# Regrouping the PSUM banks of the hand-synchronised decay-GNN kernel: two alternating transpose banks and one accumulator bank per row-tile parity

A Trainium2 kernel in raw Bass, reviewed for correctness before it was run.

## The reference

~~~python
import numpy as np
import jax
import jax.numpy as jnp
def _softmax(x, axis=-1):
    return jax.nn.softmax(x, axis=axis)
def _gelu(x):
    return jax.nn.gelu(x, approximate=True)
def _silu(x):
    return jax.nn.silu(x)
def _sigmoid(x):
    return jax.nn.sigmoid(x)
def _layernorm(x, axis=-1, eps=1e-05):
    m = jnp.mean(x, axis=axis, keepdims=True)
    v = jnp.var(x, axis=axis, keepdims=True)
    return (x - m) / jnp.sqrt(v + eps)
def _scatter_add(tgt, idx, src, axis=0):
    return tgt.at[idx].add(src)
def _segment_sum(src, seg, n):
    return jax.ops.segment_sum(src, seg, n)
kernel_name = 'mk_adj_resnorm_d1_adj_r2_58db30'
def setup_inputs(seed: int=0):
    np.random.seed(seed)
    _w = jnp.asarray
    def _rec_inputs():
        import jax
        import jax.numpy as jnp
        _gk = jax.random.key(seed)
        x = -9.806e-05 + 1 * jax.random.normal(jax.random.fold_in(_gk, 1), (4096, 64), jnp.float32)
        _w = (1.0 + jnp.arange(4096, dtype=jnp.float32)) ** (-0.5)
        _w = _w / _w.mean()
        _pij = jnp.clip(0.00390625 * _w[:, None] * _w[None, :], 0.0, 1.0)
        _a = jax.random.uniform(jax.random.fold_in(_gk, 2), (4096, 4096)) < _pij
        _af = _a.astype(jnp.float32)
        adj = _af
        return (x, adj)
    x, adj = _rec_inputs()
    def _L0_gnn_setup():
        import jax, jax.numpy as jnp
        import numpy as np
        N, D_IN, D_OUT = (4096, 64, 64)
        MAX_NEIGH = 100
        DECAY = 0.5
        key = jax.random.key(seed)
        k1, k2, k3, k4 = jax.random.split(key, 4)
        stdv = 1.0 / np.sqrt(D_OUT)
        inputs = {'input': jax.random.normal(k1, (N, D_IN), dtype=jnp.float32), 'adj': jax.random.randint(k2, (N, N), 0, 2).astype(jnp.float32), 'weight': jax.random.uniform(k3, (D_IN, D_OUT), minval=-stdv, maxval=stdv, dtype=jnp.float32), 'bias': jax.random.uniform(k4, (D_OUT,), minval=-stdv, maxval=stdv, dtype=jnp.float32)}
        return inputs
    _L0_gnn_all = _L0_gnn_setup()
    _L0_gnn_in = {k: v for k, v in _L0_gnn_all.items() if k in ('weight', 'bias')}
    del _L0_gnn_all
    return {'x': x, 'adj': adj, 'L0_gnn_weight': _L0_gnn_in['weight'], 'L0_gnn_bias': _L0_gnn_in['bias']}
def reference(x, adj, L0_gnn_weight, L0_gnn_bias):
    import jax
    import jax.numpy as jnp
    def _L0_gnn_ref(input, adj, weight, bias):
        import jax, jax.numpy as jnp
        import numpy as np
        N, D_IN, D_OUT = (4096, 64, 64)
        MAX_NEIGH = 100
        DECAY = 0.5
        support = input @ weight
        mask = (adj != 0).astype(support.dtype)
        rank = jnp.cumsum(mask, axis=1)
        deg = rank[:, -1:]
        k = jnp.minimum(deg, float(MAX_NEIGH))
        pos = rank - (deg - k)
        w = mask * jnp.where(pos > 0, DECAY ** (k - pos), 0.0)
        out = w @ support + bias
        return out
    x = _layernorm(x + _L0_gnn_ref(x, adj, L0_gnn_weight, L0_gnn_bias), axis=-1)
    return x
_drawn_inputs = setup_inputs
def setup_inputs(seed=0):
    import zlib
    import numpy as np
    out = dict(_drawn_inputs(seed))
    spreads = {}
    factors = {}
    for name, (base, spread) in spreads.items():
        noise = np.random.default_rng([zlib.crc32(name.encode()), seed]).standard_normal(out[name].shape)
        drawn = base * np.exp(spread * noise) if base else spread * noise
        out[name] = jnp.asarray(drawn.astype(out[name].dtype))
    for name, factor in factors.items():
        out[name] = (out[name] * factor).astype(out[name].dtype)
    return out
~~~

## The kernel before

This version failed with a data race:

~~~text
PsumBankConflict: PSUM bank conflict (core 0): DVE READ(sum_ps) and the earlier PE WRITE(sum_ps) both use PSUM bank 7, partitions 0-31, and nothing orders them: the earlier instruction is PE instruction #196 and engine DVE is only synchronized with PE instructions through #172. Two engines may not access one 2048-byte PSUM bank within the same 32-partition quadrant at the same time, reads included and whether or not their bytes overlap (here partitions 0-127 on PE and 0-127 on DVE): the bank is one single-ported RAM per partition and the hardware does not arbitrate. On trn2 the NEFF runs to completion and NRT reports TRAINIUM_NC_ERROR_TYPE_PSUM_COLLISION (NRT_EXEC_COMPLETED_WITH_ERR, code 1004), a colliding read can return corrupted data and a colliding Activation or DVE write is mostly dropped; measured for every pairing of a PE write, an Activation read or write and a DVE read or write in one block, clean across quadrants and across banks. Order the two with a semaphore wait, or put them on different banks. (neuron-cc's scheduler fences such pairs, in a pass concourse does not run; Tile serializes the accesses to each PSUM bank.)
Prior Instruction I-637 :  PE Matmult out=[dt.float32@sum_ps_set+192:[[512, 128], [1, 192]]] in=[dt.bfloat16@parts_set+2496:[[6336, 128], [1, 192]], dt.bfloat16@weights2_set+768:[[896, 128], [1, 128]]] start_tensor_calc=False stop_tensor_calc=False tile_size=(128, 128) tile_position=(0, 0)  update:S[multiplied]++1
[cut]
~~~

~~~python
import concourse.bass as bass
from concourse import mybir
from contextlib import ExitStack
def gnn_decay_resnorm_kernel(nc: bass.Bass, x: bass.AP, adj: bass.AP, weight: bass.AP, bias: bass.AP, out: bass.AP):
    fp32, bf16, i16 = mybir.dt.float32, mybir.dt.bfloat16, mybir.dt.int16
    ALU = mybir.AluOpType
    ACT = mybir.ActivationFunctionType
    AX = mybir.AxisListType
    P = 128
    N, D = x.shape
    MAX_NEIGH = 100
    EPS = 1e-5
    LSB = 128
    REAL, CARRY, ONES = P - 2, P - 2, P - 1
    NB = -(-N // REAL)
    PAD = NB * REAL
    TILES = N // P
    U = 4
    GROUPS = TILES // U
    CHUNK = [7, 7, 7, 6, 6]
    CH0 = [0, 7, 14, 21, 27]
    K = len(CHUNK)
    CW = max(CHUNK) * P
    TR_BANK = [0, 1, 2, 0, 1]
    BY_DVE = (1, 3)
    RING = 4
    LAG = 3
    ABOVE = -LSB
    TAG = 2 ** 14
    SELF = TAG - LSB
    SCALE = 2.0 ** (127 - MAX_NEIGH)
    ONE0 = LSB * (MAX_NEIGH + 1) - TAG - (ABOVE * (REAL - 1) + SELF + ABOVE)
    assert sum(CHUNK) == NB and ONE0 == -28 * LSB
    x_rows = x.rearrange("(t p) d -> p t d", p=P)
    out_rows = out.rearrange("(t p) d -> p t d", p=P)
    ctx = ExitStack()
    with ctx:
        def sb(name, shape, dt):
            return ctx.enter_context(nc.sbuf_tensor(name, shape, dt))
        def pb(name, shape, dt):
            return ctx.enter_context(nc.psum_tensor(name, shape, dt))
        def sem(name):
            return ctx.enter_context(nc.semaphore(name))
        adj_sb = [sb(f"adj_sb{u}", [P, PAD], fp32) for u in range(U)]
        marks = [sb(f"marks{u}", [P, NB, P], bf16) for u in range(U)]
        marksT = [sb(f"marksT{n}", [P, CW], bf16) for n in range(RING)]
        weights = [sb(f"weights{n}", [P, CW], i16) for n in range(RING)]
        h64 = sb("h64", [P, NB, 64], bf16)
        h32 = sb("h32", [P, NB, 32], bf16)
        h16 = sb("h16", [P, NB, 16], bf16)
        h8 = sb("h8", [P, NB, 8], bf16)
        block_sum = sb("block_sum", [P, NB], fp32)
        c128 = sb("c128", [P, NB - 1], fp32)
        x_sb = sb("x_sb", [P, TILES, D], fp32)
        xT = sb("xT", [D, PAD], fp32)
        w_sb = sb("w_sb", [D, D], fp32)
        bias_sb = sb("bias_sb", [P, D], fp32)
        xb = sb("xb", [P, TILES, D], fp32)
        support = sb("support", [P, NB, D], fp32)
        rest = sb("rest", [P, NB, D], fp32)
        parts = sb("parts", [P, NB, 3, D], bf16)
        ident_f = sb("ident_f", [P, P], fp32)
        ident = sb("ident", [P, P], bf16)
        rule_f = sb("rule_f", [P, P], fp32)
        rule = sb("rule", [P, P], bf16)
        z = sb("z", [P, U, D], fp32)
        zx = sb("zx", [P, U, D], fp32)
        stats = sb("stats", [P, U, 6], fp32)
        mv = sb("mv", [P, U, 2], fp32)
        veps = sb("veps", [P, U], fp32)
        rstd = sb("rstd", [P, U], fp32)
        mhalf = sb("mhalf", [P, U], fp32)
        eps = sb("eps", [P, U], fp32)
        zeros = sb("zeros", [P, NB], fp32)
        ones = sb("ones", [P, NB], fp32)
        y = sb("y", [P, 2, U, D], fp32)
        tr_ps = [pb(f"tr_ps{n}", [P, 1024], bf16) for n in range(3)]
        bits_ps = pb("bits_ps", [P, 2, 1024], fp32)
        sum_ps = pb("sum_ps", [P, 512], fp32)
        flat_ps = bits_ps[:, :, :].rearrange("p a b -> p (a b)")
        sums = [sum_ps[:, h * 3 * D:(h + 1) * 3 * D] for h in range(2)]
        adj_in = [sem(f"adj_in{u}") for u in range(U)]
        x_in, w_in, bias_in, out_done = sem("x_in"), sem("w_in"), sem("bias_in"), sem("out_done")
        pool_step = sem("pool_step")
        consts = sem("consts")
        support_T = sem("support_T")
        xT_done = sem("xT_done")
        support_out = sem("support_out")
        split = sem("split")
        reset = sem("reset")
        masked = sem("masked")
        halved = sem("halved")
        carried = sem("carried")
        transposed = sem("transposed")
        marksT_act, marksT_dve = sem("marksT_act"), sem("marksT_dve")
        counted = sem("counted")
        weighed = sem("weighed")
        multiplied = sem("multiplied")
        summed = sem("summed")
        added = sem("added")
        bn1, bn2 = sem("bn1"), sem("bn2")
        norm = sem("norm")
        HSTEPS, NSTEPS = 5, 4
        block = ctx.enter_context(nc.Block())
        def act_copies(k):
            return len([n for n in range(k) if n not in BY_DVE])
        def dve_copies(k):
            return k - act_copies(k)
        def wait_marksT(eng, g, u, k):
            t = g * U + u
            if k in BY_DVE:
                eng.wait_ge(marksT_dve, t * dve_copies(K) + dve_copies(k + 1))
            else:
                eng.wait_ge(marksT_act, t * act_copies(K) + act_copies(k + 1))
        def back(g, u, k, lag):
            s = u * K + k - lag
            return g + s // (U * K), s // K % U, s % K
        @block.sync
        def _(sp):
            def load(g, u, first):
                if not first:
                    sp.wait_ge(masked, 2 * ((g - 1) * U + u + 1))
                sp.dma_start(adj_sb[u][:, 0:N], adj[bass.ds((g * U + u) * P, P), :]).then_inc(adj_in[u], 16)
            def store(g, half):
                sp.wait_ge(norm, NSTEPS * (g + 1))
                sp.dma_start(out_rows[:, bass.ds(g * U, U), :], y[:, half]).then_inc(out_done, 16)
            sp.dma_start(x_sb[:], x_rows).then_inc(x_in, 16)
            sp.dma_start(w_sb[:], weight).then_inc(w_in, 16)
            sp.dma_start(bias_sb[:], bias.rearrange("(o d) -> o d", o=1).broadcast_to([P, D])).then_inc(bias_in, 16)
            for u in range(U):
                load(0, u, True)
            for u in range(U):
                load(1, u, False)
            with sp.Fori(1, GROUPS // 2) as h:
                for i in range(2):
                    for u in range(U):
                        load(h * 2 + i, u, False)
                    store(h * 2 + i - 2, i)
            for i in range(2):
                store(GROUPS - 2 + i, i)
            sp.wait_ge(out_done, 16 * GROUPS)
        @block.gpsimd
        def _(pool):
            gp = nc.gpsimd
            n_step = [0]
            def step(ins):
                n_step[0] += 1
                ins.then_inc(pool_step, 1)
            def wait_steps():
                pool.wait_ge(pool_step, n_step[0])
            step(gp.memset(ident_f[:], 0.0))
            step(gp.iota(rule_f[:], pattern=[[-LSB, P]], base=ONE0, channel_multiplier=0,
                         allow_small_or_imprecise_dtypes=True))
            step(gp.memset(xT[:, N:PAD], 0.0))
            wait_steps()
            step(gp.affine_select(out=ident_f[:], in_=ident_f[:], compare_op=ALU.not_equal, fill=1.0, base=0,
                                  pattern=[[-1, P]], channel_multiplier=1))
            step(gp.affine_select(out=rule_f[:], in_=rule_f[:], compare_op=ALU.is_ge, fill=float(ABOVE), base=-ONES,
                                  pattern=[[0, P]], channel_multiplier=1))
            wait_steps()
            step(gp.affine_select(out=rule_f[:], in_=rule_f[:], compare_op=ALU.is_gt, fill=0.0, base=0,
                                  pattern=[[-1, P]], channel_multiplier=1))
            step(gp.tensor_copy(ident[:], ident_f[:]))
            wait_steps()
            step(gp.affine_select(out=rule_f[:], in_=rule_f[:], compare_op=ALU.not_equal, fill=float(SELF), base=0,
                                  pattern=[[-1, P]], channel_multiplier=1))
            wait_steps()
            step(gp.memset(rule_f[:, REAL:P], 0.0))
            wait_steps()
            gp.tensor_copy(rule[:], rule_f[:]).then_inc(consts, 1)
            for u in range(U):
                gp.memset(adj_sb[u][:, N:PAD], 0.0).then_inc(consts, 1)
                gp.memset(marks[u][:, :, CARRY:P], 1.0).then_inc(consts, 1)
            gp.memset(c128[:], float(P)).then_inc(consts, 1)
            gp.memset(parts[:], 0.0).then_inc(consts, 1)
            step(gp.memset(mhalf[:], -0.5))
            step(gp.memset(eps[:], EPS))
            step(gp.memset(zeros[:], 0.0))
            step(gp.memset(ones[:], 1.0))
            pool.wait_ge(consts, 2 * U + 3)
            R = REAL
            pool.wait_ge(support_out, 2)
            gp.tensor_copy(parts[0:R, :, 0, :], support[0:R]).then_inc(split, 1)
            pool.wait_ge(split, 1)
            gp.tensor_tensor(rest[0:R], support[0:R], parts[0:R, :, 0, :], ALU.subtract).then_inc(split, 1)
            pool.wait_ge(split, 2)
            gp.tensor_copy(parts[0:R, :, 1, :], rest[0:R]).then_inc(split, 1)
            pool.wait_ge(split, 3)
            gp.tensor_tensor(rest[0:R], rest[0:R], parts[0:R, :, 1, :], ALU.subtract).then_inc(split, 1)
            pool.wait_ge(split, 4)
            gp.tensor_copy(parts[0:R, :, 2, :], rest[0:R]).then_inc(split, 1)
            pool.wait_ge(x_in, 16)
            pool.wait_ge(bias_in, 16)
            step(gp.tensor_tensor(xb[:], x_sb[:], bias_sb[:, None, :].broadcast_to([P, TILES, D]), ALU.add))
            wait_steps()
            def normalise(g, half, first):
                pool.wait_ge(summed, U * (g + 1))
                gp.tensor_tensor(zx[:], z[:], xb[:, bass.ds(g * U, U), :], ALU.add).then_inc(added, 1)
                pool.wait_ge(bn2, U * (g + 1))
                gp.tensor_tensor(veps[:], mv[:, :, 1], eps[:], ALU.add).then_inc(norm, 1)
                pool.wait_ge(norm, NSTEPS * g + 1)
                gp.tensor_tensor(rstd[:], veps[:], mhalf[:], ALU.pow).then_inc(norm, 1)
                if not first:
                    pool.wait_ge(out_done, 16 * (g - 1))
                gp.tensor_tensor(y[:, half], zx[:], mv[:, :, 0:1].broadcast_to([P, U, D]),
                                 ALU.subtract).then_inc(norm, 1)
                pool.wait_ge(norm, NSTEPS * g + 3)
                gp.tensor_tensor(y[:, half], y[:, half], rstd[:, :, None].broadcast_to([P, U, D]),
                                 ALU.mult).then_inc(norm, 1)
            def reset_carries(g):
                for u in range(U):
                    pool.wait_ge(transposed, K * (g * U + u + 1))
                    gp.tensor_tensor(marks[u][:, :, CARRY], zeros[:], ones[:], ALU.add).then_inc(reset, 1)
            reset_carries(0)
            normalise(0, 0, True)
            reset_carries(1)
            normalise(1, 1, True)
            with pool.Fori(1, GROUPS // 2) as h:
                for i in range(2):
                    reset_carries(h * 2 + i)
                    normalise(h * 2 + i, i, False)
        @block.tensor
        def _(pe):
            mm = nc.tensor.matmul
            pe.wait_ge(consts, 2 * U + 3)
            pe.wait_ge(x_in, 16)
            for h in range(2):
                if h:
                    pe.wait_ge(xT_done, h)
                for n in range(TILES // 2):
                    last = nc.tensor.transpose(flat_ps[0:D, n * P:(n + 1) * P], x_sb[:, h * TILES // 2 + n, :],
                                               ident_f[:])
                last.then_inc(support_T, 1)
            pe.wait_ge(w_in, 16)
            pe.wait_ge(xT_done, 2)
            for b in range(NB):
                dst = flat_ps[0:REAL, b * D:(b + 1) * D] if b < NB - 1 else sum_ps[0:REAL, 0:D]
                last = mm(dst, xT[:, b * REAL:(b + 1) * REAL], w_sb[:], start=True, stop=True)
            last.then_inc(support_T, 1)
            def transposes(g, u, k, first):
                if k == 0:
                    pe.wait_ge(carried, g * U + u + 1)
                before = [n for n in range(u * K + k) if TR_BANK[n % K] == TR_BANK[k]]
                if before:
                    wait_marksT(pe, g, before[-1] // K, before[-1] % K)
                elif not first:
                    wait_marksT(pe, g - 1, U - 1, max(n for n in range(K) if TR_BANK[n] == TR_BANK[k]))
                for n in range(CHUNK[k]):
                    last = nc.tensor.transpose(tr_ps[TR_BANK[k]][:, n * P:(n + 1) * P],
                                               marks[u][:, CH0[k] + n, :], ident[:])
                last.then_inc(transposed, 1)
            def count(g, u, k, first):
                s = u * K + k
                wait_marksT(pe, g, u, k)
                if s >= 2 or not first:
                    pe.wait_ge(weighed, g * (U * K) + s - 1)
                else:
                    pe.wait_ge(support_out, 2)
                for c in range(0, CHUNK[k] * P, 512):
                    e = min(c + 512, CHUNK[k] * P)
                    last = mm(bits_ps[:, s % 2, c:e], rule[:], marksT[s % RING][:, c:e], start=True, stop=True)
                last.then_inc(counted, 1)
            def product(g, u, k, first):
                s = u * K + k
                pe.wait_ge(weighed, g * (U * K) + s + 1)
                if k == 0:
                    if u >= 2 or not first:
                        pe.wait_ge(summed, g * U + u - 1)
                    elif u == 0:
                        pe.wait_ge(split, 5)
                w = weights[s % RING][:].bitcast(bf16)
                for n in range(CHUNK[k]):
                    b = CH0[k] + n
                    last = mm(sums[u % 2], w[:, n * P:(n + 1) * P], parts[:, b].rearrange("p a d -> p (a d)"),
                              start=(b == 0), stop=(b == NB - 1))
                last.then_inc(multiplied, 1)
            def group(g, first):
                for u in range(U):
                    for k in range(K):
                        s = u * K + k
                        transposes(g, u, k, first)
                        for fn, lag in ((count, 1), (product, LAG)):
                            if s >= lag or not first:
                                fn(*back(g, u, k, lag), first and s >= lag)
            group(0, True)
            with pe.Fori(1, GROUPS) as g:
                group(g, False)
            for d in range(LAG):
                if d < 1:
                    count(GROUPS - 1, U - 1, K - 1, False)
                product(*back(GROUPS - 1, U - 1, K - 1, LAG - 1 - d), False)
        @block.scalar
        def _(act):
            H = N // 2
            for h in range(2):
                act.wait_ge(support_T, h + 1)
                nc.scalar.copy(xT[:, h * H:(h + 1) * H], flat_ps[0:D, 0:H]).then_inc(xT_done, 1)
            act.wait_ge(support_T, 3)
            nc.scalar.mul(support[0:REAL, 0:NB - 1, :].rearrange("p b d -> p (b d)"),
                          flat_ps[0:REAL, 0:(NB - 1) * D], SCALE).then_inc(support_out, 1)
            nc.scalar.mul(support[0:REAL, NB - 1, :], sum_ps[0:REAL, 0:D], SCALE).then_inc(support_out, 1)
            def copy_marks(g, u, k, first):
                s = u * K + k
                act.wait_ge(transposed, g * (U * K) + s + 1)
                if s >= RING or not first:
                    act.wait_ge(counted, g * (U * K) + s + 1 - RING)
                c = CHUNK[k] * P
                nc.scalar.copy(marksT[s % RING][:, 0:c].bitcast(fp32),
                               tr_ps[TR_BANK[k]][:, 0:c].bitcast(fp32)).then_inc(marksT_act, 1)
            def weigh(g, u, k, first):
                s = u * K + k
                act.wait_ge(counted, g * (U * K) + s + 1)
                if s >= RING or not first:
                    act.wait_ge(multiplied, g * (U * K) + s + 1 - RING)
                c = CHUNK[k] * P
                nc.scalar.activation(weights[s % RING][:, 0:c], bits_ps[:, s % 2, 0:c],
                                     ACT.Relu).then_inc(weighed, 1)
            def group(g, first):
                for u in range(U):
                    for k in range(K):
                        if k not in BY_DVE:
                            copy_marks(g, u, k, first)
                        s = u * K + k
                        if s >= 1 or not first:
                            weigh(*back(g, u, k, 1), first and s >= 1)
            group(0, True)
            with act.Fori(1, GROUPS) as g:
                group(g, False)
            weigh(GROUPS - 1, U - 1, K - 1, False)
        @block.vector
        def _(dve):
            v = nc.vector
            HALF = NB // 2 + 1
            def mark(g, u, part, first):
                lo, hi = (0, HALF) if part == 0 else (HALF, NB)
                if part == 0:
                    dve.wait_ge(adj_in[u], 16 * (g + 1))
                    if not first:
                        dve.wait_ge(reset, (g - 1) * U + u + 1)
                v.tensor_scalar(marks[u][:, lo:hi, 0:REAL],
                                adj_sb[u][:, lo * REAL:hi * REAL].rearrange("p (b c) -> p b c", c=REAL),
                                0.0, 1.0, ALU.not_equal, ALU.add).then_inc(masked, 1)
            def block_sums(g, u, steps):
                t = g * U + u
                src = [marks[u], h64, h32, h16]
                dst = [h64, h32, h16, h8]
                for n in steps:
                    if n == 0:
                        dve.wait_ge(masked, 2 * t + 2)
                    else:
                        dve.wait_ge(halved, HSTEPS * t + n)
                    if n < 4:
                        w = 64 >> n
                        v.tensor_tensor(dst[n][:, :, :], src[n][:, :, 0:w], src[n][:, :, w:2 * w],
                                        ALU.add).then_inc(halved, 1)
                    elif n == 4:
                        v.tensor_reduce(block_sum[:], h8[:, :, :], AX.X, ALU.add).then_inc(halved, 1)
                    else:
                        v.tensor_tensor_scan(marks[u][:, NB - 2::-1, CARRY], block_sum[:, NB - 1:0:-1], c128[:],
                                             1.0, ALU.add, ALU.subtract).then_inc(carried, 1)
            def copy_marks(g, u, k, first):
                s = u * K + k
                dve.wait_ge(transposed, g * (U * K) + s + 1)
                if s >= RING or not first:
                    dve.wait_ge(counted, g * (U * K) + s + 1 - RING)
                c = CHUNK[k] * P
                v.tensor_copy(marksT[s % RING][:, 0:c].bitcast(fp32),
                              tr_ps[TR_BANK[k]][:, 0:c].bitcast(fp32)).then_inc(marksT_dve, 1)
            def add_parts(g, u, first):
                dve.wait_ge(multiplied, K * (g * U + u + 1))
                if u == 0 and not first:
                    dve.wait_ge(added, g)
                v.tensor_reduce(z[:, u, :], sums[u % 2].rearrange("p (a d) -> p d a", a=3), AX.X,
                                ALU.add).then_inc(summed, 1)
            def statistics(g, first):
                dve.wait_ge(added, g + 1)
                for u in range(U):
                    v.bn_stats(stats[:, u, :], zx[:, u, :]).then_inc(bn1, 1)
            def wait_statistics(g, first):
                dve.wait_ge(bn1, U * (g + 1))
                if not first:
                    dve.wait_ge(norm, NSTEPS * g)
            def aggregate():
                for u in range(U):
                    v.bn_aggr(mv[:, u, :], stats[:, u, :]).then_inc(bn2, 1)
            def tile(g, u, first):
                tile0 = first and u == 0
                if u == 3 and not first:
                    wait_statistics(g - 1, False)
                mark(g, u, 0, first)
                if u == 3 and not first:
                    aggregate()
                if not tile0:
                    g1, u1 = (g, u - 1) if u else (g - 1, U - 1)
                    copy_marks(g1, u1, 1, first)
                mark(g, u, 1, first)
                block_sums(g, u, (0,))
                if not tile0:
                    copy_marks(g1, u1, 3, first)
                block_sums(g, u, (1, 2, 3, 4, 5))
                if not (first and u < 2):
                    add_parts(*((g, u - 2, first) if u >= 2 else (g - 1, u + 2, False)))
                if u == 2 and not first:
                    statistics(g - 1, False)
            dve.wait_ge(consts, 2 * U + 3)
            for u in range(U):
                tile(0, u, True)
            with dve.Fori(1, GROUPS) as g:
                for u in range(U):
                    tile(g, u, False)
            G = GROUPS - 1
            add_parts(G, U - 2, False)
            copy_marks(G, U - 1, 1, False)
            copy_marks(G, U - 1, 3, False)
            add_parts(G, U - 1, False)
            statistics(G, False)
            wait_statistics(G, False)
            aggregate()
_INS = ['x', 'adj', 'L0_gnn_weight', 'L0_gnn_bias']
_OUTS = [((4096, 64), 'float32')]
def kernel(**inputs):
    import numpy as _np
    import concourse.bacc as _bacc
    from concourse import mybir as _mybir
    from concourse.bass_utils import run_bass_kernel_spmd as _run
    nc = _bacc.Bacc("TRN2", target_bir_lowering=False, num_devices=1)
    arrays, args = {}, []
    for name in _INS:
        a = _np.ascontiguousarray(inputs[name])
        arrays[f"in_{name}_dram"] = a
        args.append(nc.dram_tensor(f"in_{name}_dram", a.shape, _mybir.dt.from_np(a.dtype), kind="ExternalInput").ap())
    for i, (shape, dtype) in enumerate(_OUTS):
        dt = _mybir.dt.from_np(_np.dtype(dtype))
        args.append(nc.dram_tensor(f"out_{i}_dram", shape, dt, kind="ExternalOutput").ap())
    gnn_decay_resnorm_kernel(nc, *args)
    r = _run(nc, [arrays], core_ids=[0])
    return r.results[0]["out_0_dram"]
~~~

## The change

The two product accumulators `sums[0]` and `sums[1]` shared one PSUM bank, so VectorE's read of one tile's sum could meet TensorE's write of the next tile's. The change gives each accumulator its own bank. It pays for the extra bank by cutting the transpose buffers from three to two, indexed by the running chunk number `s % 2`. Each transpose now waits for the copy of the chunk two steps earlier, which was the last user of that bank.

~~~diff
--- before.py
+++ after.py
@@ -20,9 +20,8 @@
     CHUNK = [7, 7, 7, 6, 6]
     CH0 = [0, 7, 14, 21, 27]
     K = len(CHUNK)
     CW = max(CHUNK) * P
-    TR_BANK = [0, 1, 2, 0, 1]
     BY_DVE = (1, 3)
     RING = 4
     LAG = 3
     ABOVE = -LSB
@@ -73,13 +72,13 @@
         eps = sb("eps", [P, U], fp32)
         zeros = sb("zeros", [P, NB], fp32)
         ones = sb("ones", [P, NB], fp32)
         y = sb("y", [P, 2, U, D], fp32)
-        tr_ps = [pb(f"tr_ps{n}", [P, 1024], bf16) for n in range(3)]
+        tr_ps = [pb(f"tr_ps{n}", [P, 1024], bf16) for n in range(2)]
         bits_ps = pb("bits_ps", [P, 2, 1024], fp32)
-        sum_ps = pb("sum_ps", [P, 512], fp32)
+        sum_ps = [pb(f"sum_ps{n}", [P, 512], fp32) for n in range(2)]
         flat_ps = bits_ps[:, :, :].rearrange("p a b -> p (a b)")
-        sums = [sum_ps[:, h * 3 * D:(h + 1) * 3 * D] for h in range(2)]
+        sums = [sum_ps[n][:, 0:3 * D] for n in range(2)]
         adj_in = [sem(f"adj_in{u}") for u in range(U)]
         x_in, w_in, bias_in, out_done = sem("x_in"), sem("w_in"), sem("bias_in"), sem("out_done")
         pool_step = sem("pool_step")
         consts = sem("consts")
@@ -233,21 +232,19 @@
                 last.then_inc(support_T, 1)
             pe.wait_ge(w_in, 16)
             pe.wait_ge(xT_done, 2)
             for b in range(NB):
-                dst = flat_ps[0:REAL, b * D:(b + 1) * D] if b < NB - 1 else sum_ps[0:REAL, 0:D]
+                dst = flat_ps[0:REAL, b * D:(b + 1) * D] if b < NB - 1 else sum_ps[0][0:REAL, 0:D]
                 last = mm(dst, xT[:, b * REAL:(b + 1) * REAL], w_sb[:], start=True, stop=True)
             last.then_inc(support_T, 1)
             def transposes(g, u, k, first):
                 if k == 0:
                     pe.wait_ge(carried, g * U + u + 1)
-                before = [n for n in range(u * K + k) if TR_BANK[n % K] == TR_BANK[k]]
-                if before:
-                    wait_marksT(pe, g, before[-1] // K, before[-1] % K)
-                elif not first:
-                    wait_marksT(pe, g - 1, U - 1, max(n for n in range(K) if TR_BANK[n] == TR_BANK[k]))
+                s = u * K + k
+                if s >= 2 or not first:
+                    wait_marksT(pe, *back(g, u, k, 2))
                 for n in range(CHUNK[k]):
-                    last = nc.tensor.transpose(tr_ps[TR_BANK[k]][:, n * P:(n + 1) * P],
+                    last = nc.tensor.transpose(tr_ps[s % 2][:, n * P:(n + 1) * P],
                                                marks[u][:, CH0[k] + n, :], ident[:])
                 last.then_inc(transposed, 1)
             def count(g, u, k, first):
                 s = u * K + k
@@ -297,17 +294,17 @@
                 nc.scalar.copy(xT[:, h * H:(h + 1) * H], flat_ps[0:D, 0:H]).then_inc(xT_done, 1)
             act.wait_ge(support_T, 3)
             nc.scalar.mul(support[0:REAL, 0:NB - 1, :].rearrange("p b d -> p (b d)"),
                           flat_ps[0:REAL, 0:(NB - 1) * D], SCALE).then_inc(support_out, 1)
-            nc.scalar.mul(support[0:REAL, NB - 1, :], sum_ps[0:REAL, 0:D], SCALE).then_inc(support_out, 1)
+            nc.scalar.mul(support[0:REAL, NB - 1, :], sum_ps[0][0:REAL, 0:D], SCALE).then_inc(support_out, 1)
             def copy_marks(g, u, k, first):
                 s = u * K + k
                 act.wait_ge(transposed, g * (U * K) + s + 1)
                 if s >= RING or not first:
                     act.wait_ge(counted, g * (U * K) + s + 1 - RING)
                 c = CHUNK[k] * P
                 nc.scalar.copy(marksT[s % RING][:, 0:c].bitcast(fp32),
-                               tr_ps[TR_BANK[k]][:, 0:c].bitcast(fp32)).then_inc(marksT_act, 1)
+                               tr_ps[s % 2][:, 0:c].bitcast(fp32)).then_inc(marksT_act, 1)
             def weigh(g, u, k, first):
                 s = u * K + k
                 act.wait_ge(counted, g * (U * K) + s + 1)
                 if s >= RING or not first:
@@ -364,9 +361,9 @@
                 if s >= RING or not first:
                     dve.wait_ge(counted, g * (U * K) + s + 1 - RING)
                 c = CHUNK[k] * P
                 v.tensor_copy(marksT[s % RING][:, 0:c].bitcast(fp32),
-                              tr_ps[TR_BANK[k]][:, 0:c].bitcast(fp32)).then_inc(marksT_dve, 1)
+                              tr_ps[s % 2][:, 0:c].bitcast(fp32)).then_inc(marksT_dve, 1)
             def add_parts(g, u, first):
                 dve.wait_ge(multiplied, K * (g * U + u + 1))
                 if u == 0 and not first:
                     dve.wait_ge(added, g)
~~~

## The check

The check is the build for the chip, then a run in the instruction-level simulator with its race detector on. The run must end, and the outputs must be finite and agree with the reference within bounds. The ways it can end:

A. it passes
B. a data race: two accesses to the same memory (SBUF, PSUM or DRAM) that nothing orders, a PSUM bank conflict among them
C. a semaphore race: a wait that different increments can meet, or an increment or clear that is not ordered with a wait and can change what the wait sees
D. deadlock or hang: instructions wait on each other for ever, whether the build finds the cycle, the simulator stops, or the run times out
E. NaN or inf turns up in an output or on the way
F. wrong values: finite, but they differ from the reference by more than the check allows
G. a read of memory that was never written or still holds another tile's data, or an access out of bounds
H. the build refuses the kernel: no space, an operand or instruction that the hardware rules do not allow, or a check of the builder such as low-precision accumulation
I. the chip stops the program with an error

## The review, before the run

**PSUM space.** `tr_ps` takes two banks, `bits_ps` four (8 KiB) and `sum_ps` two. That is eight, exactly full.

**`sum_ps[0/1]`.** PE writes in `product`, and DVE reads in `add_parts` after `multiplied >= K*(g*U+u+1)`. The next writer of that bank waits for `summed >= g*U+u-1`, so tile u-2 has been read. Tile u-1 lies in the other bank. The Trainium skill's page "PSUM — Partial Sum Buffer" forbids two engines in one bank and quadrant and allows different banks, so the reported conflict is closed. The setup use of `sum_ps[0]` is ordered through `support_out` and `split`.

**`tr_ps[s % 2]`.** U*K = 20 is even, so parity is stable across groups. `wait_marksT(pe, *back(g, u, k, 2))` names the last reader of the bank. For s = 0 and 1 in later groups, `back` gives (g-1, 3, 3) and (g-1, 3, 4), which is right. The counts hold: ACT makes three copies per tile and DVE two.

**`marksT`, `weights`, `bits_ps`.** The ring waits use `counted` and `multiplied` at s-4 and `weighed` at s-2. All are consistent.

**`marks`.** PE reads after `carried`. Pool resets after all five `transposed`. DVE rewrites after `reset`. Safe.

**`z`, `zx`, `mv`, `stats`.** `summed`, `added`, `bn1`, `bn2` and `norm` order these. Safe.

**`adj_in[u]`.** One load at a time is in flight per semaphore, because the next waits for `masked`. Safe.

**`out_done`.** Pool waits for `16 * (g - 1)` while stores g-2 and g-1 may both be in flight on one semaphore. The Trainium skill's page "DMA: Bandwidth & Descriptors" warns about this pattern. In time the stores are a whole group apart, but no wait separates them. This is a secondary risk of C.

**Numerics.** Values, scaling and the three-way bf16 split are untouched. `parts` and the padding columns are initialised.

**Order of waits, steady state.** DVE's `tile(g, u)` copies chunks 1 and 3 of tile u-1, and only then runs `add_parts` for tile u-2. At PE step (u-1, 2) the order is `transposes(u-1,2)`, `count(u-1,1)`, `product(u-2,4)`. The count needs DVE's copy of (u-1, 1), which precedes `add_parts(u-2)` in DVE's stream. The loop makes progress.

**Order of waits, tail.** After the loop DVE runs:

`add_parts(G, U - 2, False)`
`copy_marks(G, U - 1, 1, False)`

The order is the reverse of the steady state. With G = 7, `add_parts(7, 2)` waits for `multiplied >= 5*(28+3) = 155`. The 155th increment is `product(7,2,4)`, chunk index 14.

With `LAG = 3`, PE issues that product at step 17, which is (u=3, k=2). In `((count, 1), (product, LAG))` the count goes first, and at step 17 it is `count(7,3,1)`. Chunk 1 is in `BY_DVE`, so it waits for `marksT_dve >= 31*2 + 1 = 63`.

DVE's last loop tile copied (7,2,1) and (7,2,3), leaving `marksT_dve` at 62. The 63rd increment is the `copy_marks(G, U - 1, 1, False)` that stands behind the blocked `add_parts`. PE stops with `multiplied` at 154, one short of 155.

PE waits for DVE's copy, and DVE waits for PE's product. No other engine increments either semaphore. Pool then never gets `summed >= 32`, and SP never gets the last `norm`.

With a lag of 2 the product would fall at step 16, beside `count(3,0)`, whose copy is made by ACT; the tail would then be sound. The earlier run stopped in the third tile of the first group, so it never exercised this tail. The change does not touch it.

The place that deserves the least trust is the opening order of DVE's tail. Moving both copies ahead of `add_parts(G, U - 2)` would match the loop.

Chances: A 4%, B 3%, C 7%, D 83%, E 0.5%, F 1%, G 0.5%, H 0.5%, I 0.5%.

Forecast: D

## The result

The version deadlocked.

~~~text
DeadlockException: Deadlock detected!
simulate(): machine quiescent with 7 timeline(s) still parked — deadlock:
  core 0 I-1300: parked on SemWait { wait: SyncWait { sync_type: semaphore, id: 120, ant_name: Some("marksT_dve"), wait_mode: sem_ge_reg, wait_value: None, wait_reg: Some("PE_tmp_1296") }, receive_overhead_ns: 12 }
  core 0 I-1624: parked on SemWait { wait: SyncWait { sync_type: semaphore, id: 121, ant_name: Some("counted"), wait_mode: sem_ge_reg, wait_value: None, wait_reg: Some("Activation_tmp_1621") }, receive_overhead_ns: 4 }
  core 0 I-1969: parked on SemWait { wait: SyncWait { sync_type: semaphore, id: 123, ant_name: Some("multiplied"), wait_mode: sem_ge_imm, wait_value: Some(155), wait_reg: None }, receive_overhead_ns: 7 }
  core 0 I-1971: parked on DeviceAcquire { device: Engine { engine: DVE, component: WAIT_STAGE }, role: OTHER, parts: DeviceParts { mask: 65535, mode: 0 } }
  core 0 I-2031: parked on DeviceAcquire { device: Engine { engine: Pool, component: WAIT_STAGE }, role: OTHER, parts: DeviceParts { mask: 65535, mode: 0 } }
  core 0 I-207: parked on SemWait { wait: SyncWait { sync_type: semaphore, id: 128, ant_name: Some("norm"), wait_mode: sem_ge_imm, wait_value: Some(32), wait_reg: None }, receive_overhead_ns: 0 }
  core 0 I-375: parked on SemWait { wait: SyncWait { sync_type: semaphore, id: 118, ant_name: Some("transposed"), wait_mode: sem_ge_reg, wait_value: None, wait_reg: Some("Pool_tmp_372") }, receive_overhead_ns: 35 }
  Core 0: DVE waits for PE, PE waits for DVE.
  The program has branches, so an instruction said to be still to come may never run.
  Core 0: DVE is stuck at I-1969 (TensorReduce, kernel.py:370): multiplied (Sem123) is 154 and must be >= 155. PE I-882 (Matmult, kernel.py:271) adds 1 on each pass of its loop, and PE is stuck in that loop at I-1300; 22 more instructions would add to it.
  Core 0: PE is stuck at I-1300 (RegisterAlu, just before kernel.py:258): marksT_dve (Sem120) is 62 and must be >= 63. DVE I-1972 (TensorCopy, kernel.py:364) would add 1, but comes 2 instructions after I-1969, where DVE is stuck; 1 more instruction would add to it.
  Core 0: SP is stuck at I-207 (DMACopy, kernel.py:125): norm (Sem128) is 28 and must be >= 32. PL I-341 (TensorTensor, kernel.py:199) adds 1 on each pass of its loop, and PL is stuck in that loop at I-375; 7 more instructions would add to it.
[cut]
~~~

## The repair

A later version passed the same check. Against the failing version:

~~~diff
--- before.py
+++ after.py
@@ -79,7 +79,8 @@
         flat_ps = bits_ps[:, :, :].rearrange("p a b -> p (a b)")
         sums = [sum_ps[n][:, 0:3 * D] for n in range(2)]
         adj_in = [sem(f"adj_in{u}") for u in range(U)]
-        x_in, w_in, bias_in, out_done = sem("x_in"), sem("w_in"), sem("bias_in"), sem("out_done")
+        x_in, w_in, bias_in = sem("x_in"), sem("w_in"), sem("bias_in")
+        out_done = [sem(f"out_done{n}") for n in range(2)]
         pool_step = sem("pool_step")
         consts = sem("consts")
         support_T = sem("support_T")
@@ -122,7 +123,7 @@
                 sp.dma_start(adj_sb[u][:, 0:N], adj[bass.ds((g * U + u) * P, P), :]).then_inc(adj_in[u], 16)
             def store(g, half):
                 sp.wait_ge(norm, NSTEPS * (g + 1))
-                sp.dma_start(out_rows[:, bass.ds(g * U, U), :], y[:, half]).then_inc(out_done, 16)
+                sp.dma_start(out_rows[:, bass.ds(g * U, U), :], y[:, half]).then_inc(out_done[half], 16)
             sp.dma_start(x_sb[:], x_rows).then_inc(x_in, 16)
             sp.dma_start(w_sb[:], weight).then_inc(w_in, 16)
             sp.dma_start(bias_sb[:], bias.rearrange("(o d) -> o d", o=1).broadcast_to([P, D])).then_inc(bias_in, 16)
@@ -137,7 +138,8 @@
                     store(h * 2 + i - 2, i)
             for i in range(2):
                 store(GROUPS - 2 + i, i)
-            sp.wait_ge(out_done, 16 * GROUPS)
+            for i in range(2):
+                sp.wait_ge(out_done[i], 16 * GROUPS // 2)
         @block.gpsimd
         def _(pool):
             gp = nc.gpsimd
@@ -192,15 +194,15 @@
             pool.wait_ge(bias_in, 16)
             step(gp.tensor_tensor(xb[:], x_sb[:], bias_sb[:, None, :].broadcast_to([P, TILES, D]), ALU.add))
             wait_steps()
-            def normalise(g, half, first):
+            def normalise(g, half, stored):
                 pool.wait_ge(summed, U * (g + 1))
                 gp.tensor_tensor(zx[:], z[:], xb[:, bass.ds(g * U, U), :], ALU.add).then_inc(added, 1)
                 pool.wait_ge(bn2, U * (g + 1))
                 gp.tensor_tensor(veps[:], mv[:, :, 1], eps[:], ALU.add).then_inc(norm, 1)
                 pool.wait_ge(norm, NSTEPS * g + 1)
                 gp.tensor_tensor(rstd[:], veps[:], mhalf[:], ALU.pow).then_inc(norm, 1)
-                if not first:
-                    pool.wait_ge(out_done, 16 * (g - 1))
+                if stored is not None:
+                    pool.wait_ge(out_done[half], 16 * stored)
                 gp.tensor_tensor(y[:, half], zx[:], mv[:, :, 0:1].broadcast_to([P, U, D]),
                                  ALU.subtract).then_inc(norm, 1)
                 pool.wait_ge(norm, NSTEPS * g + 3)
@@ -211,13 +213,13 @@
                     pool.wait_ge(transposed, K * (g * U + u + 1))
                     gp.tensor_tensor(marks[u][:, :, CARRY], zeros[:], ones[:], ALU.add).then_inc(reset, 1)
             reset_carries(0)
-            normalise(0, 0, True)
+            normalise(0, 0, None)
             reset_carries(1)
-            normalise(1, 1, True)
+            normalise(1, 1, None)
             with pool.Fori(1, GROUPS // 2) as h:
                 for i in range(2):
                     reset_carries(h * 2 + i)
-                    normalise(h * 2 + i, i, False)
+                    normalise(h * 2 + i, i, h)
         @block.tensor
         def _(pe):
             mm = nc.tensor.matmul
@@ -406,8 +408,8 @@
                 for u in range(U):
                     tile(g, u, False)
             G = GROUPS - 1
+            copy_marks(G, U - 1, 1, False)
             add_parts(G, U - 2, False)
-            copy_marks(G, U - 1, 1, False)
             copy_marks(G, U - 1, 3, False)
             add_parts(G, U - 1, False)
             statistics(G, False)
~~~

## Which parts matter

Each of these was run through the same check:

- only the part of the repair at lines 214 to 216 (from `normalise(0, 0, True)`) of the failing version: was refused by the build ("ValueError: I-276: sem-ge-imm wait on semaphore #107 (out_done) compares with -16, which the hardware reads as unsigned 4294967280. A wait value must be between 0 and 2147483647. /   line 433, in kernel: r = _run(nc, [arrays], core_ids=[0])")
- only the part of the repair at lines 220 to 410 (from `normalise(h * 2 + i, i, False)`) of the failing version: was refused by the build ("ValueError: Cannot take boolean of RuntimeValue at compile time! Try & or | instead /   line 432, in kernel: gnn_decay_resnorm_kernel(nc, *args) /   line 141, in gnn_decay_resnorm_kernel: @block.gpsimd")
- the repair without its part at lines 214 to 216 (from `normalise(0, 0, True)`) of the failing version: deadlocked, as before
- the repair without its part at lines 220 to 410 (from `normalise(h * 2 + i, i, False)`) of the failing version: deadlocked, as before

## Why

The fault is the order of the first lines of the DVE tail, set against PE's order in the last trip of its loop.

`add_parts(G, U - 2, False)`
`copy_marks(G, U - 1, 1, False)`

`GROUPS` is 32/4 = 8, so the tail works on group 7. In code order DVE meets `add_parts(7, 2)` first and the copy of chunk (7,3,1) after it. The first waits with `dve.wait_ge(multiplied, K * (g * U + u + 1))`, which is 5 × 31 = 155.

PE adds one to `multiplied` per chunk. The 155th increment is `product(7,2,4)`, step number 14 of the group. With `LAG = 3` it is issued at step 17, which is u = 3, k = 2. There `((count, 1), (product, LAG))` puts `count(7,3,1)` before it.

Chunk 1 is in `BY_DVE`, so that count waits for `marksT_dve` at 31 × 2 + 1 = 63. DVE had made two copies for each of 31 tiles, which is 62. The 63rd is the copy standing behind DVE's blocked `add_parts`.

So PE's waiter (`count(7,3,1)`) precedes the product that DVE needs, and DVE's waiter (`add_parts(7,2)`) precedes the copy that PE needs. The message has the same numbers: `multiplied` is 154 and must be 155, and `marksT_dve` is 62 and must be 63. PE is stuck just before kernel.py:258. That is the `mm` line of `count`, since the `mm` of `product`, thirteen lines below, is reported at 271.

The other engines follow. ACT waits for `counted`, and Pool waits for `transposed`. SP waits for `norm` 32, which stands at 28.

Inside the loop the cycle cannot form, because `tile` copies chunks 1 and 3 of tile u-1 before `add_parts` of tile u-2. Only the tail reversed this.

The change under review did not write the tail, `LAG` or the order of count and product. The version before has the same tail, so by the code it held the same cycle. Its run stopped at the bank conflict first.

The line that removes the fault is the moved `copy_marks(G, U - 1, 1, False)`. After the move the 63rd copy needs the transposes of step 16 and the count of step 12, both of which PE issues without needing `add_parts(7,2)`. PE then runs the count and the product, `multiplied` reaches 155 and DVE goes on. Chunk (7,3,3) can stay behind `add_parts(7,2)`, because its count comes at step 19, after the 155th increment. This cures the cycle rather than hiding it, and the repaired version passed.

The two-semaphore `out_done` and the `stored` argument are a separate matter. They order the rewriting of `y` against the stores and have no place in the PE/DVE cycle.

The part runs need care, since each mixes two forms of one interface:

- The part at 214 to 216 alone put `None` into the old `if not first`, so the wait became 16 × (0 − 1) = −16 and the build refused it.
- The part at 220 to 410 alone passed the loop value into `not first` and was refused.
- The repair without 214 to 216 deadlocked. By the code, `True` is not `None`, so Pool waits in group 0 for `out_done[0]` to reach 16. The store that would raise it waits for `norm` 4, which Pool has not reached. That is a different cycle, and no wait list for it is shown.
- The repair without 220 to 410 deadlocked. It keeps the old tail, and `False` makes the `out_done` wait zero. This fits the tail as the cause.

No run moved the one line by itself. Whether that alone passes, or whether the single `out_done` would then be reported, is not run and not settled.

## On a chip

It would hang a chip too: PE and DVE each stand at a semaphore wait whose next increment lies behind the other's wait, so the execution would end in a timeout. This rests on the code's wait counts and on the Trainium skill's page "Debugging Trainium Hangs", which names an unsatisfiable set of semaphore waits as a cause of kernel hangs; no chip run is shown.

## The review in hindsight

The review chose D and named the cycle before the run. The deciding step was to leave the changed PSUM lines once they were closed and to compare the tail's order with the loop's: "The order is the reverse of the steady state." It then counted both semaphores, 154 against 155 and 62 against 63, and the tool printed those values.

One detail is off. "Pool then never gets `summed >= 32`" names a wait that Pool does not reach. In the last group `reset_carries` comes before `normalise`. Its fourth wait is for `transposed` at 5 × 32 = 160, while PE had finished the transposes of step 17, which makes 158. The tool shows Pool parked on `transposed`.

The proposed cure moved both copies, which is not run; the passing repair moved only the first. The secondary worry about `out_done` matches a part of the repair, but no run shows it failing.

## What to carry to other kernels

In a hand-written software pipeline, compare the drain after the loop with the loop body line by line for each engine. A reordered pair there can make a cycle that no steady-state trip has. Count the last semaphore increment that each tail wait needs, and list what the producing engine must pass before issuing it, including the lag of each stage. When a change clears an early failure, trace on to the end of the program, because code that the earlier run never reached has not been checked.
